# A change to a kernel

A Trainium2 kernel in Tile for eight cores. Each change is traced through the code before it is run; then its result is given, and at the end why.

## The inputs

From the reference program:

~~~python
kernel_name = 'mk_seq_postln_d1_jaxref_r4_19c1e3'
~~~

The reference program's inputs, by name, type and shape, before any split over the cores:

~~~text
L0_attn_x: bfloat16 [4, 1024, 512]
L0_attn_w_qkv: bfloat16 [512, 6144]
L0_attn_w_o: bfloat16 [2048, 512]
L0_ffn_router_w: bfloat16 [32, 512]
L0_ffn_e_bias: bfloat16 [32]
L0_ffn_W_gate: bfloat16 [32, 512, 256]
L0_ffn_W_up: bfloat16 [32, 512, 256]
L0_ffn_W_down: bfloat16 [32, 256, 512]
L0_ffn_shared_gate: bfloat16 [512, 512]
L0_ffn_shared_up: bfloat16 [512, 512]
L0_ffn_shared_down: bfloat16 [512, 512]
~~~

## The kernel

This version passes the check below. Parts that the changes do not touch are left out, as marked.

~~~python
import numpy as np
import ml_dtypes
import concourse.bass as bass
import concourse.tile as tile
from concourse import mybir
_N_CORES = 8
F32 = mybir.dt.float32
BF = mybir.dt.bfloat16
I32 = mybir.dt.int32
U32 = mybir.dt.uint32
ALU = mybir.AluOpType
ACT = mybir.ActivationFunctionType
AX = mybir.AxisListType
GROUPS = [list(range(8))]
ALL8 = ("core_a", "core_b", "hbm")
B, S, D = 4, 1024, 512
NH, DH = 16, 128
E, K, I = 32, 4, 256
CAP = 160
SCALE_QK = 1.0 / float(np.sqrt(np.float32(DH)))
# ... lines 21 to 26 left out
def _consts():
    bf = ml_dtypes.bfloat16
    c = {}
    c["ident"] = np.eye(128, dtype=np.float32).astype(bf)
    t = np.arange(128)
    c["upper"] = (t[:, None] <= t[None, :]).astype(np.float32).astype(bf)
    pb, pj, pr = t // 32, (t % 32) // 8, t % 8
    blk = pb * 8 + pr
    c["tri"] = ((pj[:, None] == pj[None, :]) & (blk[:, None] < blk[None, :])).astype(np.float32).astype(bf)
    sl = np.arange(640)
    stab = np.where((sl[None, :] // CAP) == pj[:, None], sl[None, :] % CAP, -1)
    c["stab"] = stab.astype(np.float32).astype(bf)
    c["base"] = (blk * 128).astype(np.float32)[:, None].astype(bf)
# ... lines 40 to 45 stand in the diff
        hs[2 + h, h] = 1.0
    c["hsel"] = hs.reshape(4, 256).astype(bf)
    c["ones1"] = np.ones((128, 1), np.float32)
    sel = np.zeros((8, 32, 8, 32), np.float32)
    ltm = np.zeros((8, 32, 8), np.float32)
    for p in range(8):
        for r in range(8):
            for j in range(4):
                sel[p, 4 * p + j, r, j * 8 + r] = 1.0
            if r < p:
                ltm[p, :, r] = 1.0
    c["sel"] = sel.reshape(8, 32, 256).astype(bf)
    c["ltm"] = ltm
    return c
def _weave(main, *fills):
    for step, _ in enumerate(main):
        for start, per, g in fills:
            if step >= start:
                for _ in range(per):
                    next(g, None)
def _drain(*gens):
    live = list(gens)
    while live:
        for g in list(live):
            try:
                next(g)
            except StopIteration:
                live.remove(g)
def _seq(*parts):
    for p in parts:
        if callable(p):
            p = p()
        if p is not None and hasattr(p, "__next__"):
            yield from p
        else:
            yield
def _wait(n):
    for _ in range(n):
        yield
def kernel(tc: tile.TileContext, ins: dict, outs: list) -> None:
# ... lines 86 to 92 left out
    cd = {k: nc.inline_tensor(np.ascontiguousarray(v), name="cst_" + k) for k, v in cst.items()}
    pid = nc.sync.partition_id()
    pid_act = nc.scalar.partition_id()
    x1_dram = nc.dram_tensor("x1_all", [B * S, D], BF)
    y_dram = [nc.dram_tensor(f"y_all{i}", [E * CAP, D], BF) for i in range(2)]
    from contextlib import ExitStack
    with ExitStack() as st:
        cp = st.enter_context(tc.tile_pool(name="const", bufs=1))
        wp = st.enter_context(tc.tile_pool(name="wts", bufs=1))
        big = st.enter_context(tc.tile_pool(name="big", bufs=1))
        sm = st.enter_context(tc.tile_pool(name="small", bufs=2))
        keep = st.enter_context(tc.tile_pool(name="keep", bufs=1))
        psS = st.enter_context(tc.tile_pool(name="psS", bufs=2, space=bass.MemoryType.PSUM))
        psO = st.enter_context(tc.tile_pool(name="psO", bufs=1, space=bass.MemoryType.PSUM))
        psM = st.enter_context(tc.tile_pool(name="psM", bufs=2, space=bass.MemoryType.PSUM))
        def pipeline(slow):
            def cload(name, shape, dt, src=None):
                t = cp.tile(shape, dt, name="c_" + name)
                nc.sync.dma_start(out=t[:], in_=cd[name][:, :] if src is None else src)
                return t
            ident = cload("ident", [128, 128], BF)
            xn0 = big.tile([128, 8, D], BF, name="xn", tag="xn", bufs=2)
            for q in range(4):
                nc.sync.dma_start(out=xn0[:, 2 * q:2 * q + 2, :],
                                  in_=x[0, q * 256:(q + 1) * 256, :].rearrange("(n p) d -> p n d", p=128))
            wq_sb = wp.tile([128, 4, 2, 256], BF, name="wq_sb")
            wqv = wqkv.rearrange("(c p) (s f) -> p c s f", p=128, s=3)
            for s3 in range(2):
                nc.scalar.dma_start(out=wq_sb[:, :, s3, :], in_=wqv[:, :, s3, bass.ds(pid_act * 256, 256)])
            xown = keep.tile([128, B, D], BF, name="xown")
            nc.scalar.dma_start(out=xown[:], in_=x[:, bass.ds(pid_act * 128, 128), :].rearrange("b p d -> p b d"))
            ones1 = cload("ones1", [128, 1], F32)
            wv_sb = big.tile([128, 4, 2048], BF, name="wv_sb", tag="wvx", bufs=1)
            for q in range(2):
                nc.sync.dma_start(out=wv_sb[:, :, q * 1024:(q + 1) * 1024], in_=wqv[:, :, 2, q * 1024:(q + 1) * 1024])
            hsel = cload("hsel", [4, 2, 128], BF, src=cd["hsel"][:, :].rearrange("k (h m) -> k h m", h=2))
            wo_sb = wp.tile([128, 16, D], BF, name="wo_sb")
# ... lines 130 to 136 stand in the diff
            ebb = cp.tile([128, 32], BF, name="ebb")
            nc.sync.dma_start(out=ebb[:], in_=eb.rearrange("(o e) -> o e", o=1).broadcast_to([128, 32]))
            mhalf = cp.tile([128, 1], F32, name="mhalf")
            nc.vector.memset(mhalf[:], -0.5)
            sel = cload("sel", [32, 8, 32], BF, src=cd["sel"][bass.ds(pid, 1), :, :].rearrange("o e (r m) -> (o e) r m", r=8))
            ltm = cload("ltm", [32, 8], F32, src=cd["ltm"][bass.ds(pid, 1), :, :].rearrange("o e r -> (o e) r"))
            ones32 = cload("ones32", [32, 128], BF)
            tri = cload("tri", [128, 128], BF)
# ... lines 145 to 150 stand in the diff
                for c in range(4):
                    nc.tensor.transpose(ps[:, c, :], rwn[:, c * 128:(c + 1) * 128], ident[:32, :32])
                nc.vector.tensor_copy(rwT[:], ps[:])
            def load_T(w, name, dst):
                n = big.tile([128, 4, 512], BF, name="wnat", tag="xn", bufs=2)
                nc.sync.dma_start(out=n[:], in_=w.rearrange("(c p) d -> p c d", p=128))
                t = wp.tile([128, 4, 512], BF, name=name)
                dst.append(t)
                yield from _wait(6)
                for dk in range(4):
                    p = psM.tile([128, 512], BF, name="pm")
                    for ik in range(4):
                        nc.tensor.transpose(p[:, ik * 128:(ik + 1) * 128], n[:, ik, dk * 128:(dk + 1) * 128], ident[:])
                    nc.vector.tensor_copy(t[:, dk, :], p[:])
                    yield
            wd_sb = wp.tile([128, 4, 2, 512], BF, name="wd_sb")
            def load_experts():
                wgu = big.tile([128, 2, 4, 4, 256], BF, name="wgu", tag="wvx", bufs=1)
                wg_sb, wu_sb = wgu[:, 0], wgu[:, 1]
                for j in range(4):
                    nc.sync.dma_start(out=wg_sb[:, j], in_=wg[j].rearrange("(c p) i -> p c i", p=128))
# ... lines 172 to 174 left out
            carry = [keep.tile([32, 1], F32, name=f"carry{b}") for b in range(B + 1)]
            nc.vector.memset(carry[0][:], 0.0)
            dtab = keep.tile([128, 128], BF, name="dtab")
# ... lines 178 to 185 left out
                    p = psM.tile([128, 512], BF, name="pm")
# ... lines 187 to 192 left out
                    p = psM.tile([128, 512], BF, name="pm")
# ... lines 194 to 196 left out
            def gather_xT(b):
                xT = big.tile([128, 8, 4, 128], BF, name="xT", bufs=2)
                xTs.append(xT)
                with tc.collective(replica_groups=GROUPS, stream="x", shared_outs=[xT[:]], sems=1) as cc:
                    (s,) = cc.sems
                    inc = cc.remote_dma_broadcast_einops(xT[:], xoT[:, b], remote_sem=s, repeat="R p c f -> S p R c f")
                    cc.wait_inc(s, inc, acquire=[xT[:]])
            vT = big.tile([128, B, 2, 8, 128], F32, name="vT", bufs=1)
            def project_v():
                for c16 in range(16):
                    r, h = c16 // 2, c16 % 2
                    p = psM.tile([128, 512], F32, name="pm")
                    for c in range(4):
                        nc.tensor.matmul(p[:].rearrange("p (b t) -> p b t", b=B), wv_sb[:, c, c16 * 128:(c16 + 1) * 128],
                                         xoT[:, :, c, :], start=(c == 0), stop=(c == 3))
                    nc.vector.tensor_copy(vT[:, :, h, r, :], p[:].rearrange("p (b t) -> p b t", b=B))
                    yield
            qks = {}
            def project(b):
                xT = xTs[b]
                qks[b] = {}
                for h in range(2):
                    for s2 in (1, 0):
                        t = qks[b][h, s2] = big.tile([128, S], BF, name="qk", bufs=8)
                        for half in range(2):
                            p = psM.tile([128, 512], F32, name="pm")
                            for c in range(4):
                                nc.tensor.matmul(p[:].rearrange("p (r t) -> p r t", r=4),
                                                 wq_sb[:, c, s2, h * 128:(h + 1) * 128],
                                                 xT[:, half * 4:(half + 1) * 4, c, :], start=(c == 0), stop=(c == 3))
                                if c == 1:
                                    yield
                            ev(half if b == 0 and h == 0 else 1)(t[:, half * 512:(half + 1) * 512], p[:])
                            yield
            def scores(b, h, qt):
                p = psS.tile([128, S], F32, name="S")
                for half in range(2):
                    nc.tensor.matmul(p[:, half * 512:(half + 1) * 512], qks[b][h, 0][:, qt * 128:(qt + 1) * 128],
                                     qks[b][h, 1][:, half * 512:(half + 1) * 512], start=True, stop=True)
                return p
            accs = []
            c4s = {}
            def attend(b):
                c4 = c4s[b] = big.tile([128, 8, 4], BF, name="c4", bufs=2)
                rs = sm.tile([128, 2, 8], F32, name="rsum")
                rb = sm.tile([128, 2, 8], BF, name="rb")
                prs, cps = {}, {}
# ... lines 244 to 251 stand in the diff
                    if qt == 7:
                        cs = sm.tile([128, 8], F32, name="cs")
# ... lines 254 to 264 stand in the diff
                        nm = sm.tile([128, 1], F32, name="slow_nm")
                        nc.vector.tensor_scalar(nm[:], m[:], -SCALE_QK, None, op0=ALU.mult)
                        nc.scalar.activation(pr[:], p[:], ACT.Exp, bias=nm[:], scale=SCALE_QK, accum_out=rs[:, h, qt:qt + 1])
                    else:
# ... lines 269 to 276 stand in the diff
                cnt = sm.tile([128, 1], F32, name="okc")
                rf = rs[:].rearrange("p h q -> p (h q)")
                nc.vector.tensor_scalar(ok[:], rf, float(2.0 ** -60), None, op0=ALU.is_ge)
                nc.vector.scalar_tensor_tensor(ok2[:], rf, float(2.0 ** 60), ok[:], op0=ALU.is_le, op1=ALU.mult,
                                               accum_out=cnt[:])
                acc = keep.tile([128, 4], F32, name=f"okacc{b}")
                if b == 0:
                    nc.vector.tensor_copy(acc[:], cnt[:].broadcast_to([128, 4]))
                else:
                    nc.vector.tensor_tensor(acc[:], accs[b - 1][:], cnt[:].broadcast_to([128, 4]), op=ALU.add)
                accs.append(acc)
            def exchange_c(b):
                c4 = c4s[b]
                p = psM.tile([4, 8, 128], BF, name="pm")
                for kt in range(8):
                    nc.tensor.transpose(p[:, kt, :], c4[:, kt, :], ident[:])
                cs = sm.tile([4, 8, 136], BF, name="csend", bufs=1)
                nc.vector.tensor_copy(cs[:, :, 0:128], p[:])
                pf = psM.tile([4, 1], F32, name="pm")
                nc.tensor.matmul(pf[:], accs[b][:], ones1[:], start=True, stop=True)
                nc.vector.tensor_scalar(cs[:, :, 128:136], pf[:].unsqueeze(2).broadcast_to([4, 8, 8]),
                                        2048.0 * (b + 1) - 0.5, None, op0=ALU.is_lt)
                crecv = sm.tile([4, 8, 136], BF, name="crecv")
                with tc.collective(replica_groups=GROUPS, stream="c", shared_outs=[crecv[:]], sems=1) as cc:
                    (s,) = cc.sems
                    inc = cc.remote_dma_broadcast_einops(crecv[:], cs[:], remote_sem=s, rearrange="R p S f -> S p R f")
                    cc.wait_inc(s, inc, acquire=[crecv[:]])
                crs[b] = crecv
            def layernorm_stats(t):
# ... lines 306 to 311 left out
                rs = sm.tile([128, 1], F32, name="bnrs")
                nc.gpsimd.tensor_tensor(rs[:], ve[:], mhalf[:], op=ALU.pow)
                return mv, rs
            def tokens(b):
                crecv = crs[b]
                vc = big.tile([128, 2, 8, 128], BF, name="vc", tag="xn", bufs=2)
                pa = psO.tile([128, 512], F32, name="pa")
# ... lines 319 to 321 left out
                        p = psM.tile([128, 4, 128], F32, name="pm")
# ... lines 323 to 332 left out
                mv, rs = layernorm_stats(t[:])
# ... lines 334 to 339 left out
                yield from _wait(LATLN)
                p = psM.tile([128, 8, 128], BF, name="pm")
# ... lines 342 to 349 left out
                yield from _wait(1)
                pl = psM.tile([128, 32], F32, name="pm")
# ... lines 352 to 354 left out
                ex = sm.tile([128, 32], F32, name="r_ex")
# ... lines 356 to 362 left out
                hi = sm.tile([128, 8, 2], F32, name="r_hi")
                lo = sm.tile([128, 8, 2], F32, name="r_lo")
                nc.vector.tensor_tensor(hi[:], v4[:, :, :, 0], v4[:, :, :, 1], op=ALU.max)
                nc.vector.tensor_tensor(lo[:], v4[:, :, :, 0], v4[:, :, :, 1], op=ALU.min)
                t1 = sm.tile([128, 8], F32, name="r_t1")
# ... lines 368 to 394 left out
                ei = keep.tile([128, 4], F32, name=f"ei{b}")
                nc.vector.tensor_copy(ei[:], mi[:, 0:4])
                oh = keep.tile([128, 4, 32], BF, name=f"oh{b}")
                nc.vector.tensor_tensor(oh[:], iota32[:].unsqueeze(1).broadcast_to([128, 4, 32]),
                                        ei[:].unsqueeze(2).broadcast_to([128, 4, 32]), op=ALU.is_equal)
                mm = keep.tile([128, 32], BF, name=f"mm{b}")
                with nc.allow_low_precision(reason="0/1 counts"):
                    nc.vector.reduce_sum(mm[:], oh[:].rearrange("p k e -> p e k"), axis=AX.X)
                yield from _wait(2)
                pc = psM.tile([32, 128], F32, name="pm")
                nc.tensor.matmul(pc[:], mm[:], upper[:], start=True, stop=True)
                cT = sm.tile([32, 128], BF, name="cT")
                nc.vector.tensor_copy(cT[:], pc[:])
                tk = tks[b] = dict(x1h=x1h, cT=cT, mm=mm, ei=ei, oh=oh, x1s=x1, x1T=x1T)
                calls[b] = exchange_tok(b, tk)
                exchange_x1(b, tk)
                yield
                ow = sm.tile([128, 4, 32], F32, name="r_ow", bufs=1)
                nc.vector.tensor_tensor(ow[:], oh[:], sc0[:].unsqueeze(1).broadcast_to([128, 4, 32]), op=ALU.mult)
                w4 = sm.tile([128, 4], F32, name="r_w4")
                nc.vector.reduce_sum(w4[:], ow[:], axis=AX.X)
                wsum = sm.tile([128, 1], F32, name="r_ws")
                nc.vector.reduce_sum(wsum[:], w4[:], axis=AX.X)
                nc.vector.tensor_scalar(wsum[:], wsum[:], 1e-20, None, op0=ALU.add)
                wr = sm.tile([128, 1], F32, name="r_wr")
                nc.vector.reciprocal(wr[:], wsum[:])
                wk = keep.tile([128, 4], F32, name=f"wk{b}")
                nc.vector.tensor_scalar(wk[:], w4[:], wr[:], 2.5, op0=ALU.mult, op1=ALU.mult)
                tk["wk"] = wk
                yield
            def shared(b):
# ... lines 426 to 432 stand in the diff
                        nc.tensor.matmul(pg[:, 0, :], sgT[:, c, ik * 128:(ik + 1) * 128], x1T[:, c, :], start=(c == 0), stop=(c == 3))
                    for c in range(4):
                        nc.tensor.matmul(pg[:, 1, :], suT[:, c, ik * 128:(ik + 1) * 128], x1T[:, c, :], start=(c == 0), stop=(c == 3))
                    th = sm.tile([128, 128], F32, name="sh_th", bufs=1)
                    nc.scalar.activation(th[:], pg[:, 0, :], ACT.Tanh, scale=0.5)
                    tg = sm.tile([128, 128], F32, name="sh_tg", bufs=1)
                    nc.vector.scalar_tensor_tensor(tg[:], th[:], 1.0, pg[:, 0, :], op0=ALU.add, op1=ALU.mult)
                    nc.vector.scalar_tensor_tensor(h[:, ik, :], tg[:], 0.5, pg[:, 1, :], op0=ALU.mult, op1=ALU.mult)
                    yield
                yield
                pd = psM.tile([128, 512], F32, name="pm")
                for ik in range(4):
                    nc.tensor.matmul(pd[:], h[:, ik, :], sdT[:, ik, :], start=(ik == 0), stop=(ik == 3))
                nc.vector.tensor_tensor(tk["x1s"][:], pd[:], tk["x1s"][:], op=ALU.add)
                yield
            def exchange_tok(b, tk):
                call = big.tile([32, 8, 128], BF, name="call", bufs=2)
                with tc.collective(replica_groups=GROUPS, stream="t", shared_outs=[call[:]], sems=1) as cc:
                    (s,) = cc.sems
                    inc = cc.remote_dma_broadcast_einops(call[:], tk["cT"][:], remote_sem=s, repeat="R p f -> S p R f")
                    cc.wait_inc(s, inc, acquire=[call[:]])
                return call
            def exchange_x1(b, tk):
                xv = x1_dram[b * S:(b + 1) * S, :].rearrange("(r p) d -> p r d", p=128)
                with tc.collective(replica_groups=GROUPS, stream="v", shared_outs=[xv], sems=1) as cc:
                    (s,) = cc.sems
                    inc = cc.remote_dma_broadcast_einops(xv, tk["x1h"][:], remote_sem=s, repeat="R p f -> S p R f")
                    cc.wait_inc(s, inc, acquire=[xv])
            def positions(b):
                tk, call = tks[b], calls[b]
                p = psM.tile([128, 128], F32, name="pm")
                for r in range(8):
                    nc.tensor.matmul(p[32 * b:32 * b + 32, :], sel[:, r, :], call[:, r, :], start=(r == 0), stop=(r == 7),
                                     tile_position=(0, 32 * b))
                nc.vector.tensor_copy(dtab[32 * b:32 * b + 32, :], p[32 * b:32 * b + 32, :])
                cnt = call[:, :, 127]
                tmp = sm.tile([32, 8], F32, name="p_tmp")
                pf = sm.tile([32, 1], F32, name="p_pf")
                tot = sm.tile([32, 1], F32, name="p_tot")
                nc.vector.tensor_tensor(tmp[:], cnt, ltm[:], op=ALU.mult)
                nc.vector.reduce_sum(pf[:], tmp[:], axis=AX.X)
                nc.vector.tensor_tensor(pf[:], pf[:], carry[b][:], op=ALU.add)
                nc.vector.reduce_sum(tot[:], cnt, axis=AX.X)
                nc.vector.tensor_tensor(carry[b + 1][:], tot[:], carry[b][:], op=ALU.add)
                nc.vector.tensor_scalar(pf[:], pf[:], 200.0, None, op0=ALU.min)
# ... lines 478 to 494 stand in the diff
                nc.vector.tensor_scalar(row[:], row[:], 0, E * CAP - 1, op0=ALU.max, op1=ALU.min)
                tk["wv"], tk["row"] = wv, row
                yield
            def experts(batches, ydst):
                lo, hi = 32 * batches[0], 32 * (batches[-1] + 1)
                pe = psM.tile([128, 1], F32, name="pm")
                nc.tensor.matmul(pe[:hi, :], tri[:hi, :hi], dtab[:hi, 127:128], start=True, stop=True)
                ex = sm.tile([128, 1], F32, name="e_ex")
                nc.vector.tensor_copy(ex[lo:hi], pe[lo:hi])
                en = sm.tile([128, 1], F32, name="e_en")
                nc.vector.tensor_tensor(en[lo:hi], ex[lo:hi], dtab[lo:hi, 127:128], op=ALU.add)
# ... lines 506 to 514 stand in the diff
                xg = big.tile([128, 5, D], BF, name="xg", tag="xn", bufs=2)
                xgT = big.tile([128, 4, 640], BF, name="xgT", tag="xn", bufs=2)
                for i in range(5):
                    pg = psM.tile([128, 132], F32, name="pm")
                    nc.tensor.matmul(pg[:, 0:129], ohs[lo:hi, i * 128:(i + 1) * 128], dp[lo:hi, :], start=True, stop=True)
                    le = sm.tile([128, 128], F32, name="e_le", bufs=1)
                    ct = sm.tile([128, 1], F32, name="e_ct")
                    nc.vector.tensor_scalar(le[:], pg[:, 0:128], sval[:, i:i + 1], None, op0=ALU.is_le, op1=ALU.add, accum_out=ct[:])
                    nc.vector.tensor_tensor(idx[:, i:i + 1], ct[:], pg[:, 128:129], op=ALU.add)
                    yield
                nc.vector.tensor_scalar(idx[:], idx[:], 0, B * S - 1, op0=ALU.max, op1=ALU.min)
                for i in range(5):
                    nc.gpsimd.indirect_dma_start(out=xg[:, i, :], out_offset=None, in_=x1_dram[:, :],
                                                 in_offset=bass.IndirectOffsetOnAxis(ap=idx[:, i:i + 1], axis=0))
                yield from _wait(LATG)
                for i in range(5):
                    yield
                    pt = psM.tile([128, 512], BF, name="pm")
                    for c in range(4):
                        nc.tensor.transpose(pt[:, c * 128:(c + 1) * 128], xg[:, i, c * 128:(c + 1) * 128], ident[:])
                    nc.vector.tensor_copy(xgT[:, :, i * 128:(i + 1) * 128], pt[:].rearrange("p (c t) -> p c t", c=4))
                ysb = big.tile([80, 8, D], BF, name="ysb", tag="xT", bufs=2)
                for j in range(4):
                    sl = slice(j * CAP, (j + 1) * CAP)
                    pG = psM.tile([128, 2, CAP], F32, name="pm")
                    for it in range(2):
                        for c in range(4):
                            nc.tensor.matmul(pG[:, it, :], wg_sb[:, j, c, it * 128:(it + 1) * 128], xgT[:, c, sl], start=(c == 0), stop=(c == 3))
                    pU = psM.tile([128, 2, CAP], F32, name="pm")
# ... lines 544 to 554 stand in the diff
                        py = psM.tile([80, D], F32, name="pm")
                        for it in range(2):
                            nc.tensor.matmul(py[:], hh[:, it, c * 80:(c + 1) * 80], wd_sb[:, j, it, :], start=(it == 0), stop=(it == 1))
                        nc.vector.tensor_copy(ysb[:, 2 * j + c, :], py[:])
                    yield
                yv = ydst[:, :].rearrange("(r c p) d -> p r c d", r=8, p=80)
                with tc.collective(replica_groups=GROUPS, stream="y", shared_outs=[yv], sems=1) as cc:
                    (s,) = cc.sems
# ... lines 563 to 572 stand in the diff
                yield from _wait(LATG)
                pa = psM.tile([128, D], F32, name="pm")
                for k in range(4):
                    dw = sm.tile([128, 128], BF, name="dw", bufs=4)
                    nc.vector.tensor_scalar(dw[:], ident[:], tk["wv"][:, k:k + 1], None, op0=ALU.mult)
                    nc.tensor.matmul(pa[:], dw[:], ygs[k][:], start=(k == 0), stop=(k == 3))
                t2 = sm.tile([128, D], F32, name="tsum", bufs=1)
# ... lines 580 to 586 stand in the diff
                    (s,) = cc.sems
# ... lines 588 to 594 stand in the diff
                transpose_x0()
                p0 = project(0)
                for _ in range(8):
# ... lines 598 to 635 stand in the diff
~~~

## The check

Each version is built for the chip and then run in the instruction-level simulator with its race detector on. The run must end, and the outputs must be finite and agree with the reference within bounds. A version can fail by a data race, a semaphore race, a deadlock, NaN or inf, wrong values, a read of memory that it has not written, or a refusal by the build. The simulator fills memory that was never written with NaN and refuses most reads of bytes that still belong to an earlier tile. Tile gives a tile its slot at its first write; tiles of one tag take their slots in the order in which the code first writes them, while other ready work may be reordered; a deadlock over slots is found when the kernel is built.

## Change 1, to the kernel above

~~~diff
--- before.py
+++ after.py
@@ -40,6 +40,13 @@
     c["sval"] = np.stack([((np.arange(128) + 128 * i) % CAP) for i in range(5)], 1).astype(np.float32)
     c["iota32"] = np.tile(np.arange(32, dtype=np.float32), (128, 1))
     c["ones32"] = np.ones((32, 128), np.float32).astype(bf)
+    c["slt"] = ((t[:, None] >= 96) & (t[:, None] < t[None, :])).astype(np.float32).astype(bf)
+    e = np.arange(32)
+    c["slte"] = ((e[:, None] // 4 == e[None, :] // 4) & (e[:, None] < e[None, :])).astype(np.float32).astype(bf)
+    c["iota128"] = np.tile(np.arange(128, dtype=np.float32), (128, 1)).astype(bf)
+    c["jrow"] = np.repeat((pj[:, None] == np.arange(4)[None, :]).astype(np.float32), 128, 1).astype(bf)
+    c["pidx"] = np.arange(128, dtype=np.float32)[:, None]
+    c["cbase"] = np.tile((e // 4 * 128).astype(np.float32), (128, 1))
     hs = np.zeros((4, 2, 128), np.float32)
     for h in range(2):
         hs[h, h] = 1.0
@@ -130,7 +137,7 @@
             for q in range(2):
                 nc.sync.dma_start(out=wo_sb[:, 8 * q:8 * q + 8, :],
                                   in_=wo[q * 1024:(q + 1) * 1024, :].rearrange("(c p) d -> p c d", p=128))
-            rwn = big.tile([32, D], BF, name="rwn", tag="pr", bufs=10)
+            rwn = big.tile([32, D], BF, name="rwn", tag="pr", bufs=8)
             nc.sync.dma_start(out=rwn[:], in_=rw[:, :])
             upper = cload("upper", [128, 128], BF)
             iota32 = cload("iota32", [128, 32], F32)
@@ -145,6 +152,12 @@
             stab = cload("stab", [128, 640], BF)
             basec = cload("base", [128, 1], BF)
             sval = cload("sval", [128, 5], F32)
+            slt = cload("slt", [128, 128], BF)
+            slte = cload("slte", [32, 32], BF)
+            iota128 = cload("iota128", [128, 128], BF)
+            jrow = cload("jrow", [128, 4, 128], BF, src=cd["jrow"][:, :].rearrange("p (j m) -> p j m", j=4))
+            pidx = cload("pidx", [128, 1], F32)
+            cbase = cload("cbase", [128, 32], F32)
             rwT = wp.tile([128, 4, 32], BF, name="rwT")
             def load_router():
                 ps = psM.tile([128, 4, 32], BF, name="pm")
@@ -244,8 +257,6 @@
                 def colsum(h, qt):
                     if qt == 0:
                         cps[h] = psO.tile([128, 8, 8], F32, name="cps")
-                    with nc.allow_low_precision(reason="the reciprocal row sums are matmul operands"):
-                        nc.vector.reciprocal(rb[:, h, qt:qt + 1], rs[:, h, qt:qt + 1])
                     for kt in range(8):
                         nc.tensor.matmul(cps[h][:, qt, kt:kt + 1], prs[h, qt][:, kt * 128:(kt + 1) * 128],
                                          rb[:, h, qt:qt + 1], start=True, stop=True)
@@ -254,11 +265,14 @@
                         nc.vector.reduce_sum(cs[:], cps[h][:].rearrange("p q k -> p k q"), axis=AX.X)
                         nc.vector.tensor_copy(c4[:, :, h], cs[:])
                         nc.vector.tensor_tensor(c4[:, :, 2 + h], cs[:], c4[:, :, h], op=ALU.subtract)
+                def recip(h, qt):
+                    with nc.allow_low_precision(reason="the reciprocal row sums are matmul operands"):
+                        nc.vector.reciprocal(rb[:, h, qt:qt + 1], rs[:, h, qt:qt + 1])
                 steps = [(h, qt) for h in range(2) for qt in range(8)]
-                LAG = 2
+                LAG = 3
                 for i, (h, qt) in enumerate(steps):
                     p = scores(b, h, qt)
-                    pr = prs[h, qt] = big.tile([128, S], BF, name="pr", tag="pr", bufs=10)
+                    pr = prs[h, qt] = big.tile([128, S], BF, name="pr", tag="pr", bufs=8)
                     if slow:
                         m = sm.tile([128, 1], F32, name="slow_m")
                         nc.vector.reduce_max(m[:], p[:], axis=AX.X)
@@ -269,8 +283,12 @@
                         nc.scalar.activation(pr[:], p[:], ACT.Exp, scale=SCALE_QK, accum_out=rs[:, h, qt:qt + 1])
                     if i >= LAG:
                         colsum(*steps[i - LAG])
+                    if i >= LAG - 1:
+                        recip(*steps[i - LAG + 1])
                     yield
                 for i in range(LAG):
+                    if i > 0:
+                        recip(*steps[16 - LAG + i])
                     colsum(*steps[16 - LAG + i])
                 ok = sm.tile([128, 16], F32, name="ok")
                 ok2 = sm.tile([128, 16], F32, name="ok2")
@@ -426,7 +444,7 @@
                 tk = tks[b]
                 sgT, suT, sdT = shT
                 x1T = tk["x1T"]
-                h = big.tile([128, 4, 128], BF, name="sh_h", tag="pr", bufs=10)
+                h = big.tile([128, 4, 128], BF, name="sh_h", tag="pr", bufs=8)
                 for ik in range(4):
                     pg = psM.tile([128, 2, 128], F32, name="pm")
                     for c in range(4):
@@ -478,17 +496,45 @@
                 dg = sm.tile([32, 32], BF, name="p_dg")
                 nc.vector.tensor_scalar(dg[:], ident[:32, :32], pf[:], None, op0=ALU.mult)
                 yield
-                pp = psM.tile([128, 32], F32, name="pm")
-                nc.tensor.matmul(pp[:], upper[:], tk["mm"][:], start=True, stop=False)
-                nc.tensor.matmul(pp[:], ones32[:], dg[:], start=False, stop=True)
+                pp = psM.tile([128, 64], F32, name="pm")
+                nc.tensor.matmul(pp[:, 0:32], upper[:], tk["mm"][:], start=True, stop=False)
+                nc.tensor.matmul(pp[:, 0:32], ones32[:], dg[:], start=False, stop=True)
+                compact = b == 3 and not slow
+                if compact:
+                    st = sm.tile([32, 1], F32, name="p_st", bufs=1)
+                    nc.vector.tensor_scalar(st[:], carry[b][:], float(CAP), None, op0=ALU.min)
+                    new = sm.tile([32, 1], BF, name="p_new", bufs=1)
+                    nc.vector.scalar_tensor_tensor(new[:], carry[b + 1][:], float(CAP), st[:], op0=ALU.min, op1=ALU.subtract)
+                    pb = psM.tile([32, 1], F32, name="pm")
+                    nc.tensor.matmul(pb[:], slte[:], new[:], start=True, stop=True)
+                    off = sm.tile([32, 1], F32, name="p_off", bufs=1)
+                    nc.vector.tensor_tensor(off[:], pb[:], st[:], op=ALU.subtract)
+                    ov = sm.tile([32, 1], F32, name="p_ov", bufs=1)
+                    nc.vector.tensor_tensor(ov[:], pb[:], new[:], op=ALU.add)
+                    ovb = sm.tile([32, 1], BF, name="p_ovb", bufs=1)
+                    nc.vector.tensor_scalar(ovb[:], ov[:], 128.5, None, op0=ALU.is_gt)
+                    dg2 = sm.tile([32, 32], BF, name="p_dg2", bufs=1)
+                    nc.vector.tensor_scalar(dg2[:], ident[:32, :32], off[:], None, op0=ALU.mult)
+                    nc.tensor.matmul(pp[:, 32:64], ones32[:], dg2[:], start=True, stop=True)
+                    po = psM.tile([1, 1], F32, name="pm")
+                    nc.tensor.matmul(po[:], ovb[:], ones32[:, 0:1], start=True, stop=True)
+                    tk["over"] = sm.tile([1, 1], F32, name="p_over", bufs=1)
+                    nc.vector.tensor_copy(tk["over"][:], po[:])
                 pm = sm.tile([128, 4, 32], F32, name="p_pm", bufs=1)
-                nc.vector.tensor_tensor(pm[:], tk["oh"][:], pp[:].unsqueeze(1).broadcast_to([128, 4, 32]), op=ALU.mult)
+                nc.vector.tensor_tensor(pm[:], tk["oh"][:], pp[:, 0:32].unsqueeze(1).broadcast_to([128, 4, 32]), op=ALU.mult)
                 p4 = sm.tile([128, 4], F32, name="p_p4")
                 nc.vector.reduce_sum(p4[:], pm[:], axis=AX.X)
                 wv = keep.tile([128, 4], F32, name=f"wv{b}")
                 nc.vector.scalar_tensor_tensor(wv[:], p4[:], float(CAP), tk["wk"][:], op0=ALU.is_le, op1=ALU.mult)
                 rowf = sm.tile([128, 4], F32, name="p_rowf")
-                nc.vector.scalar_tensor_tensor(rowf[:], tk["ei"][:], float(CAP), p4[:], op0=ALU.mult, op1=ALU.add)
+                if compact:
+                    ob = sm.tile([128, 32], F32, name="p_ob", bufs=1)
+                    nc.vector.tensor_tensor(ob[:], pp[:, 32:64], cbase[:], op=ALU.add)
+                    nc.vector.tensor_tensor(pm[:], tk["oh"][:], ob[:].unsqueeze(1).broadcast_to([128, 4, 32]), op=ALU.mult)
+                    nc.vector.reduce_sum(rowf[:], pm[:], axis=AX.X)
+                    nc.vector.tensor_tensor(rowf[:], rowf[:], p4[:], op=ALU.add)
+                else:
+                    nc.vector.scalar_tensor_tensor(rowf[:], tk["ei"][:], float(CAP), p4[:], op0=ALU.mult, op1=ALU.add)
                 nc.vector.tensor_scalar(rowf[:], rowf[:], -1.0, float(E * CAP - 1), op0=ALU.add, op1=ALU.min)
                 row = keep.tile([128, 4], I32, name=f"row{b}")
                 nc.vector.tensor_copy(row[:], rowf[:])
@@ -506,9 +552,9 @@
                 dp = sm.tile([128, 129], BF, name="e_dp")
                 nc.vector.tensor_scalar(dp[lo:hi, 0:128], dtab[lo:hi, :], ex[lo:hi], 200.0, op0=ALU.add, op1=ALU.min)
                 nc.vector.tensor_copy(dp[lo:hi, 128:129], basec[lo:hi])
-                ge = big.tile([128, 640], BF, name="e_ge", tag="pr", bufs=10)
+                ge = big.tile([128, 640], BF, name="e_ge", tag="pr", bufs=8)
                 nc.vector.tensor_scalar(ge[lo:hi], stab[lo:hi], ex[lo:hi], None, op0=ALU.is_ge)
-                ohs = big.tile([128, 640], BF, name="e_oh", tag="pr", bufs=10)
+                ohs = big.tile([128, 640], BF, name="e_oh", tag="pr", bufs=8)
                 nc.vector.scalar_tensor_tensor(ohs[lo:hi], stab[lo:hi], en[lo:hi], ge[lo:hi], op0=ALU.is_lt, op1=ALU.mult)
                 yield
                 idx = sm.tile([128, 5], I32, name="e_idx")
@@ -544,11 +590,11 @@
                     for it in range(2):
                         for c in range(4):
                             nc.tensor.matmul(pU[:, it, :], wu_sb[:, j, c, it * 128:(it + 1) * 128], xgT[:, c, sl], start=(c == 0), stop=(c == 3))
-                    th = big.tile([128, 2, CAP], F32, name="e_th", tag="pr", bufs=10)
+                    th = big.tile([128, 2, CAP], F32, name="e_th", tag="pr", bufs=8)
                     nc.scalar.activation(th[:], pG[:], ACT.Tanh, scale=0.5)
-                    tg = big.tile([128, 2, CAP], F32, name="e_tg", tag="pr", bufs=10)
+                    tg = big.tile([128, 2, CAP], F32, name="e_tg", tag="pr", bufs=8)
                     nc.vector.scalar_tensor_tensor(tg[:], th[:], 1.0, pG[:], op0=ALU.add, op1=ALU.mult)
-                    hh = big.tile([128, 2, CAP], BF, name="e_h", tag="pr", bufs=10)
+                    hh = big.tile([128, 2, CAP], BF, name="e_h", tag="pr", bufs=8)
                     nc.vector.scalar_tensor_tensor(hh[:], tg[:], 0.5, pU[:], op0=ALU.mult, op1=ALU.mult)
                     yield
                     for c in range(2):
@@ -563,10 +609,87 @@
                     inc = cc.remote_dma_broadcast_einops(yv, ysb[:], remote_sem=s, repeat="R p c f -> S p R c f")
                     cc.wait_inc(s, inc, acquire=[yv])
                 yield
+            def experts_last(ydst):
+                lo, hi = 96, 128
+                pe = psM.tile([128, 1], F32, name="pm")
+                nc.tensor.matmul(pe[:], tri[:], dtab[:, 127:128], start=True, stop=True)
+                en = sm.tile([128, 1], F32, name="e_en")
+                nc.vector.tensor_tensor(en[lo:hi], pe[lo:hi], dtab[lo:hi, 127:128], op=ALU.add)
+                ex = sm.tile([128, 1], F32, name="e_ex")
+                nc.vector.tensor_scalar(ex[lo:hi], pe[lo:hi], float(CAP), None, op0=ALU.min)
+                ln = sm.tile([128, 1], BF, name="e_ln", bufs=1)
+                nc.vector.scalar_tensor_tensor(ln[lo:hi], en[lo:hi], float(CAP), ex[lo:hi], op0=ALU.min, op1=ALU.subtract)
+                pc = psM.tile([128, 1], F32, name="pm")
+                nc.tensor.matmul(pc[:], slt[lo:hi, :], ln[lo:hi, :], start=True, stop=True)
+                cs = sm.tile([128, 1], F32, name="e_cs", bufs=1)
+                nc.vector.tensor_copy(cs[lo:hi], pc[lo:hi])
+                ce = sm.tile([128, 1], F32, name="e_ce", bufs=1)
+                nc.vector.tensor_tensor(ce[lo:hi], pc[lo:hi], ln[lo:hi], op=ALU.add)
+                ge = sm.tile([128, 128], BF, name="e_ge1", bufs=1)
+                nc.vector.tensor_scalar(ge[lo:hi], iota128[lo:hi], cs[lo:hi], None, op0=ALU.is_ge)
+                oh = sm.tile([128, 128], BF, name="e_oh1", bufs=1)
+                nc.vector.scalar_tensor_tensor(oh[lo:hi], iota128[lo:hi], ce[lo:hi], ge[lo:hi], op0=ALU.is_lt, op1=ALU.mult)
+                dp = sm.tile([128, 129], BF, name="e_dp")
+                nc.vector.tensor_scalar(dp[lo:hi, 0:128], dtab[lo:hi, :], cs[lo:hi], 255.0, op0=ALU.add, op1=ALU.min)
+                nc.vector.tensor_copy(dp[lo:hi, 128:129], basec[lo:hi])
+                pg = psM.tile([128, 132], F32, name="pm")
+                nc.tensor.matmul(pg[:, 0:129], oh[lo:hi, :], dp[lo:hi, :], start=True, stop=True)
+                le = sm.tile([128, 128], F32, name="e_le", bufs=1)
+                ct = sm.tile([128, 1], F32, name="e_ct")
+                nc.vector.tensor_scalar(le[:], pg[:, 0:128], pidx[:], None, op0=ALU.is_le, op1=ALU.add, accum_out=ct[:])
+                idx = sm.tile([128, 1], I32, name="e_idx1", bufs=1)
+                nc.vector.tensor_tensor(idx[:], ct[:], pg[:, 128:129], op=ALU.add)
+                nc.vector.tensor_scalar(idx[:], idx[:], 0, B * S - 1, op0=ALU.max, op1=ALU.min)
+                xg = big.tile([128, D], BF, name="xg1", tag="pr", bufs=8)
+                nc.gpsimd.indirect_dma_start(out=xg[:], out_offset=None, in_=x1_dram[:, :],
+                                             in_offset=bass.IndirectOffsetOnAxis(ap=idx[:, 0:1], axis=0))
+                pk = psM.tile([128, 4, 128], F32, name="pm")
+                for j in range(4):
+                    nc.tensor.matmul(pk[:, j, :], jrow[lo:hi, j, :], oh[lo:hi, :], start=True, stop=True)
+                mask = sm.tile([128, 4, 128], BF, name="e_mask", bufs=1)
+                nc.scalar.copy(mask[:], pk[:])
+                yield from _wait(LATG)
+                pt = psM.tile([128, 512], BF, name="pm")
+                for c in range(4):
+                    nc.tensor.transpose(pt[:, c * 128:(c + 1) * 128], xg[:, c * 128:(c + 1) * 128], ident[:])
+                xgT = big.tile([128, 4, 128], BF, name="xgT1", tag="pr", bufs=8)
+                nc.vector.tensor_copy(xgT[:], pt[:].rearrange("p (c t) -> p c t", c=4))
+                py = psO.tile([128, D], F32, name="pa")
+                hs = []
+                def down(j):
+                    for it in range(2):
+                        nc.tensor.matmul(py[:], hs[j][:, it, :], wd_sb[:, j, it, :], start=(j == 0 and it == 0), stop=(j == 3 and it == 1))
+                for j in range(4):
+                    p = psS.tile([128, 2, 4, 128], F32, name="S")
+                    for u in range(2):
+                        w = (wg_sb, wu_sb)[u]
+                        for it in range(2):
+                            for c in range(4):
+                                nc.tensor.matmul(p[:, u, it, :], w[:, j, c, it * 128:(it + 1) * 128], xgT[:, c, :], start=(c == 0), stop=(c == 3))
+                    if j > 0:
+                        down(j - 1)
+                    th = big.tile([128, 2, 128], F32, name="e_th", tag="pr", bufs=8)
+                    nc.scalar.activation(th[:], p[:, 0, 0:2, :], ACT.Tanh, scale=0.5)
+                    tg = big.tile([128, 2, 128], F32, name="e_tg", tag="pr", bufs=8)
+                    nc.vector.scalar_tensor_tensor(tg[:], th[:], 1.0, p[:, 0, 0:2, :], op0=ALU.add, op1=ALU.mult)
+                    nc.vector.scalar_tensor_tensor(tg[:], tg[:], 0.5, p[:, 1, 0:2, :], op0=ALU.mult, op1=ALU.mult)
+                    hh = big.tile([128, 2, 128], BF, name="e_h", tag="pr", bufs=8)
+                    nc.vector.tensor_tensor(hh[:], tg[:], mask[:, j, :].unsqueeze(1).broadcast_to([128, 2, 128]), op=ALU.mult)
+                    hs.append(hh)
+                    yield
+                down(3)
+                ysb = sm.tile([128, D], BF, name="ysb1", bufs=1)
+                nc.vector.tensor_copy(ysb[:], py[:])
+                yv = ydst[0:1024, :].rearrange("(r p) d -> p r d", r=8)
+                with tc.collective(replica_groups=GROUPS, stream="y", shared_outs=[yv], sems=1) as cc:
+                    (s,) = cc.sems
+                    inc = cc.remote_dma_broadcast_einops(yv, ysb[:], remote_sem=s, repeat="R p f -> S p R f")
+                    cc.wait_inc(s, inc, acquire=[yv])
+                yield
             def finish(b, tk, ysrc):
                 ygs = []
                 for k in range(4):
-                    yg = big.tile([128, D], BF, name="yg", tag="pr", bufs=10)
+                    yg = big.tile([128, D], BF, name="yg", tag="pr", bufs=8)
                     nc.gpsimd.indirect_dma_start(out=yg[:], out_offset=None, in_=ysrc[:, :],
                                                  in_offset=bass.IndirectOffsetOnAxis(ap=tk["row"][:, k:k + 1], axis=0))
                     ygs.append(yg)
@@ -580,7 +703,7 @@
                 nc.vector.tensor_tensor(t2[:], pa[:], tk["x1s"][:], op=ALU.add)
                 mv, rs = layernorm_stats(t2[:])
                 yield
-                y = big.tile([128, D], BF, name="yfin", tag="pr", bufs=10)
+                y = big.tile([128, D], BF, name="yfin", tag="pr", bufs=8)
                 nc.vector.tensor_scalar(y[:], t2[:], mv[:, 0:1], rs[:], op0=ALU.subtract, op1=ALU.mult)
                 every = big.tile([128, 8, D], BF, name="every", tag="xT", bufs=2)
                 with tc.collective(replica_groups=GROUPS, stream="o", shared_outs=[every[:]], sems=1) as cc:
@@ -588,7 +711,7 @@
                     inc = cc.remote_dma_broadcast_einops(every[:], y[:], remote_sem=s, repeat="R p f -> S p R f")
                     cc.wait_inc(s, inc, acquire=[every[:]])
                 nc.sync.dma_start(out=out[b].rearrange("(r p) d -> p r d", p=128), in_=every[:])
-            LATLN, LATG = 4, 6
+            LATLN, LATG = 4, 5
             tks, crs, calls, shT = {}, {}, {}, []
             eng = {mybir.EngineType.PE, mybir.EngineType.Activation, mybir.EngineType.DVE}
             with tc.manual_schedule(engines=eng):
@@ -598,38 +721,45 @@
                     next(p0)
                 transpose_own()
                 gather_xT(1)
+                pv, p1 = project_v(), project(1)
+                _weave(attend(0), (0, 2, p0), (4, 1, pv), (8, 1, pv), (8, 1, p1))
+                exq = lambda b: _seq(_wait(1), lambda: exchange_c(b))
+                _drain(pv, p1)
                 load_router()
-                pv = project_v()
-                p1 = project(1)
-                _weave(attend(0), (0, 2, p0), (4, 1, pv), (8, 1, pv), (8, 2, p1))
-                _drain(pv, p1)
-                exchange_c(0)
+                e0 = exq(0)
+                next(e0)
                 gather_xT(2)
                 wg_sb, wu_sb = load_experts()
-                p2, t0 = project(2), tokens(0)
-                _weave(attend(1), (0, 1, p2), (6, 2, t0))
-                exchange_c(1)
-                _drain(p2, t0)
+                p2 = project(2)
+                side = _seq(tokens(0), tokens(1), lambda: positions(0), tokens(2), lambda: positions(1))
+                _weave(attend(1), (0, 1, p2), (0, 1, e0), (6, 1, side))
+                _drain(p2)
                 gather_xT(3)
-                p3, t1 = project(3), _seq(tokens(1), lambda: positions(0))
-                _weave(attend(2), (0, 1, p3), (6, 2, t1))
-                exchange_c(2)
-                _drain(p3, t1)
-                t2 = _seq(_wait(0), tokens(2), lambda: positions(1))
+                p3, e1 = project(3), exq(1)
+                _weave(attend(2), (0, 1, p3), (0, 1, e1), (0, 1, side))
+                _drain(p3)
+                e2 = exq(2)
                 lt = _seq(load_T(sg, "sgT", shT), load_T(su, "suT", shT), load_T(sd, "sdT", shT))
-                _weave(attend(3), (0, 2, lt), (6, 2, t2))
+                _weave(attend(3), (0, 1, e2), (0, 2, lt), (0, 1, side))
                 exchange_c(3)
-                _drain(lt, t2)
-                fl = sm.tile([1, 1], F32, name="fl")
-                nc.vector.reduce_sum(fl[:], crs[3][0:1, :, 128], axis=AX.X)
-                flag = sm.tile([1, 1], I32, name="flag")
-                nc.vector.tensor_copy(flag[:], fl[:])
-                chain = _seq(_wait(4), tokens(3), _wait(5), lambda: positions(3), lambda: experts([3], y_dram[1]), lambda: shared(3), _wait(6), lambda: finish(3, tks[3], y_dram[1]))
-                fill = _seq(lambda: shared(0), lambda: positions(2), lambda: shared(1), lambda: experts([0, 1, 2], y_dram[0]), lambda: shared(2), _wait(10),
+                _drain(lt, side)
+                def flagit():
+                    fl = sm.tile([1, 1], F32, name="fl")
+                    nc.vector.reduce_sum(fl[:], crs[3][0:1, :, 128], axis=AX.X)
+                    if "over" in tks[3]:
+                        nc.vector.tensor_tensor(fl[:], fl[:], tks[3]["over"][:], op=ALU.add)
+                    flag = sm.tile([1, 1], I32, name="flag")
+                    nc.vector.tensor_copy(flag[:], fl[:])
+                    return flag
+                elast = (lambda: experts([3], y_dram[1])) if slow else (lambda: experts_last(y_dram[1]))
+                chain = _seq(tokens(3), _wait(5), lambda: positions(3), elast, lambda: shared(3), _wait(4), lambda: finish(3, tks[3], y_dram[1]))
+                fill = _seq(lambda: shared(0), lambda: positions(2), lambda: shared(1), lambda: experts([0, 1, 2], y_dram[0]), lambda: shared(2), _wait(8),
                             *[(lambda b=b: finish(b, tks[b], y_dram[0])) for b in range(3)])
-                _drain(chain, fill)
+                for gens in ([fill], [chain]) if slow else ([chain, fill],):
+                    _drain(*gens)
+                flag = flagit()
             return flag
         flag = pipeline(False)
-        unsafe = nc.values_load(flag[0:1, 0:1], min_val=0, max_val=8)
+        unsafe = nc.values_load(flag[0:1, 0:1], min_val=0, max_val=64)
         with tc.If(unsafe > 0):
             pipeline(True)
~~~

### Trace

1. The diff in order:
   - New consts `slt`, `slte`, `iota128`, `jrow`, `pidx`, `cbase`.
   - Tag `pr` drops from 10 to 8 slots everywhere.
   - `attend` goes to LAG 3, with `recip` split from `colsum` (`rb`, `cps`).
   - `positions` gets a compact branch for b == 3 in the fast pass: `pp` widened to 64 columns, new `pb` and `po` in `pm`, new row numbers, `tk["over"]`.
   - New `experts_last` uses `pm`, psO `pa`, psS `S`, tag `pr`, and `y_dram[1]` rows 0:1024.
   - LATG becomes 5.
   - The schedule is rewoven: `load_router` is later, `exchange_c` is deferred into the next attend, and one `side` sequence carries the tokens.
   - The flag is computed at the end, with max_val 64.

2. LAG. At i=2 `recip(0)` runs, at i=3 `colsum(0)` and `recip(1)`, at i=15 `colsum(12)` and `recip(13)`. The tail gives `colsum(13)`, then recip and colsum 14, then recip and colsum 15. Every `rb` column is written before its read, and each is done once. Live `pr` tiles are at most 4. In `attend(0)`, `rwn` holds one more until the later `load_router`, so 5 of 8. `cps[1]` begins at i=11, after the reduce of `cps[0]` at i=10, so bufs=1 holds.

3. PSUM total. `S` is 4 KiB, 2 banks times 2 slots. psO `cps` and `pa` take 2 banks and `pm` takes 2, so 8. The new `S` tile [128,2,4,128] F32 is also 4 KiB, and u selects its bank. Only `[:, u, 0:2, :]` is written and only that is read.

4. Can compact `positions` deadlock on `pm`? `pp` is live to the `ob` add, `pb` takes the second slot, and `po` needs a slot. `pb`'s last reader is `nc.vector.tensor_tensor(ov[:], pb[:], new[:], op=ALU.add)`, before the `ovb` that `po` needs. Slots come from a free pool, so `po` takes `pb`'s. No yield lies between `pp` and `rowf`, and the printed fill parts leave no `pm` tile live over a yield. The matmul into `pp[:, 32:64]` has start=True in the bank of `pp[:, 0:32]`. The Trainium skill's PSUM page says this clears bits, not data, and the first group is already closed.

5. Are the compact numbers exact? `new` ≤ 160, `off` lies in -160..128 in the unflagged case, and `dp` is capped at 255: all exact in BF16. `basec` reaches 31*128 = 3968, exact. Slot order in `experts_last` is row 96 + 8j + r, expert-major then rank. The prefix `pb` from `slte` plus position minus `st` gives the same slot. For slot i the token is the count of `cs + dtab[t] <= i`, plus the block base. `tri` carries earlier blocks into `pe`, so `ex` agrees with `carry`. An empty slot has a zero `pg` row, count 128, gather row 128: written by batch 0, finite, and masked to zero by `mask`.

6. Does `finish(3)` read a row of `y_dram[1]` that nobody wrote? Only rows 0:1024 are written, and zero weight times NaN would be NaN. A kept token has row < 1024 unless `over` is raised. A dropped token of a full expert has `st`=160, and p4 is at most 200 plus the local count. On the last core the row is 896 + pb - 160 + 200 + local - 1 = 935 + pb + local, so the hole needs pb + local ≥ 89. A block of 128 tokens picks 4 of 32, so local averages 16. With about 128 tokens per expert per batch against CAP 160, most experts are full by batch 3 and pb is near zero. The row is then about 950 to 980. An expert not yet full has p4 - `st` near its own small batch count. A strongly skewed router would break this; the drawn values are not printed, so a risk remains.

7. Operands. `en`, `ln`, `off` and `ob` each take one PSUM input. The `[lo:hi]` operands all begin at partition 96. `jrow`, `slt` and `oh` matmuls take K=32 at row 96 on both sides. `mask` comes out of PSUM through ScalarE, `tg` has one PSUM input, and `hh` has two SBUF inputs at partition 0.

8. `pr` late in the run: could more than 8 be live in program order? `experts_last` holds `xgT1`, `hh(j-1)`, `th`, `tg`, `hh`, about 5. Fill's `experts` holds at most `ge`/`ohs`, or `th`/`tg`/`hh` within one step and `hh` across a yield. If two `finish` calls overlap, that is 4+4 `yg` = 8. Each frees its 4 in the diagonal matmuls before `yfin` is written. Exactly 8 fits.

9. Dictionary order. `e0` sets `crs[0]` at step 0 of `attend(1)`; `side` starts at step 6. `side` gets 10 nexts there and one at step 0 of `attend(2)`; `e1` sets `crs[1]` at step 1, ahead of `side`. So `tokens(0)` needs at least 11 yields, and for `crs[2]` two tokens plus 2 from positions need 27, that is 13 each. Printed yields are 4+1+2+1+1 = 9; the rest are in left-out lines, which include nested loops. This stays undecided on the page.

10. Other slots. `call` has 2 slots: calls 0 and 1, then `positions(0)` frees one for call 2, and `positions(1)` frees one for call 3. `crecv` 2 needs 0 dead, which it is. `c4` of b and b+1 fit 2. In `exchange_c`, `p` is read before `pf`, so beside a mid-accumulation `project` tile it needs one slot; tokens' left-out lines could hold another, unseen.

11. Order of producers. In the drain, `positions(2)` falls at fill steps 7 to 8, while `positions(3)` comes after all of `tokens(3)` plus 5, so `carry[3]` and `dtab[64:96]` come first. In the slow pass fill runs wholly first. `pv` is drained before `load_experts` reuses `wvx`.

12. Space. `pr` frees 2*2048 = 4096 bytes. Consts add about 1.8 KiB. `e_mask` and `ysb1` add 1024 each, `e_ge1` and `e_oh1` 256 each, `p_ob` 128, and roughly a dozen small tiles 32 each. Net growth is about 1 KiB. The total cannot be formed from the printed lines.

13. Flag: at most 8 + 32 = 40 ≤ 64, and `carry` is computed from the same gathered counts on each core, so all cores agree.

14. Weighing: no certain fault was found. The riskiest new access is the gather from `y_dram[1]` with only 1024 rows written; the `off` term of `rowf` keeps it in range for an ordinary router. Behind it come the unseen yield counts and the space total. The forecast is that the version passes.

Verdict before the run: it passes the check (chance of passing: 69 in 100).

### Result

The version passed the check.

## Why change 1 passed

A near version deadlocked:

~~~text
concourse.bass_interp.DeadlockException: Deadlock detected!
Tile xgT_6046 (needed by I-6225, InstTensorCopy from kernel.py::581) is waiting for a slot of tag 'xn' of pool 'big' (bufs=2); all of that tag's slots are held by xgT_5937, xg_6045.
Tile pm_6235 (needed by I-6236, InstMatmult from kernel.py::592) is waiting for a slot of tag 'pm' (without tag= or offset=, a tile's tag is its name) of pool 'psM' (bufs=2); all of that tag's slots are held by pm_6220, pm_6226.
If the tiles on a line above must be live at the same time, raise bufs= for their tag or give some of them another tag.
[cut]
~~~

From that version to this one:

~~~diff
--- before.py
+++ after.py
@@ -756,5 +756,6 @@
                 fill = _seq(lambda: shared(0), lambda: positions(2), lambda: shared(1), lambda: experts([0, 1, 2], y_dram[0]), lambda: shared(2), _wait(8),
                             *[(lambda b=b: finish(b, tks[b], y_dram[0])) for b in range(3)])
-                _drain(chain, fill)
+                for gens in ([fill], [chain]) if slow else ([chain, fill],):
+                    _drain(*gens)
                 flag = flagit()
             return flag
~~~

The place most likely to break is tag `xn` in pool `big`, which has bufs=2. `experts` fills both slots with `xg` and `xgT`. With slow set, `elast` is `experts([3], y_dram[1])`, while `fill` holds `experts([0, 1, 2], y_dram[0])`. The near version alternated the two with `_drain(chain, fill)` in both passes.

The message names the outcome: xgT_6046, wanted by I-6225, waits for `xn`, held by xgT_5937 and xg_6045. The consecutive numbers suggest that xg_6045 and xgT_6046 belong to one call, and xgT_5937 to the other. That older tile is read until the `pG` and `pU` matmuls of j=3, which likely come later in the fixed PE/DVE order. The line about `pm` shows the same jam reaching a second tag.

`for gens in ([fill], [chain]) if slow else ([chain, fill],):` finishes `fill` before `chain` starts in the slow pass. The fast pass may still interleave, since `experts_last` puts `xg1` and `xgT1` in tag `pr`.

In the earlier passing kernel the start offset likely protected the pair (not run): its chain had an extra `_wait(4)`. The rule, two `xn` slots and no slot for a further `xn` tile while both are held, comes from code and message.

On a chip. No chip run of this version is shown, and a pass in the simulator leaves that open.

The trace in hindsight. The forecast was right, but the central risk was not tested. Step 11 says "In the slow pass fill runs wholly first", the deciding fact, yet uses it only for `carry` and `dtab`; step 8 counts slots of `pr` and none of `xn`. Step 7 is false in "`en`, `ln`, `off` and `ob` each take one PSUM input": `ln` reads `en` and `ex`, both SBUF, so none; both start at partition 96, so it stays legal. Step 9's count stands: `tokens` needs 13 yields, and the passing result settles that the left-out lines supply them. The result also settles step 12's space, which rested on unseen lines, and step 6's unwritten rows for these inputs only. Step 10 rested partly on left-out lines too.

To carry over. When a change shifts waits between interleaved generators, check each tag with few slots for two calls of the same function overlapping, and do so for each pass (fast and slow) separately.
